# A change to a kernel

A Trainium2 kernel in raw Bass. Each change is traced through the code before it is run; then its result is given, and at the end why.

## The inputs

From the reference program:

~~~python
kernel_name = 'mk_cond_seq_d1_seqx_r2_b22e02'
~~~

The reference program's inputs, by name, type and shape:

~~~text
x: float32 [2, 2048, 576]
cond_1152: float32 [2, 576]
L0_cond_W_qkv: float32 [576, 1728]
L0_cond_b_qkv: float32 [1728]
L0_cond_W_proj: float32 [576, 576]
L0_cond_b_proj: float32 [576]
L0_cond_W_fc1: float32 [576, 2304]
L0_cond_b_fc1: float32 [2304]
L0_cond_W_fc2: float32 [2304, 576]
L0_cond_b_fc2: float32 [576]
L0_cond_W_ada: float32 [576, 3456]
L0_cond_b_ada: float32 [3456]
~~~

## The kernel

This version passes the check below. Parts that the changes do not touch are left out, as marked.

~~~python
from contextlib import ExitStack
import numpy as np
import concourse.bass as bass
from concourse import mybir
F = mybir.dt.float32
R = mybir.dt.float32r
ALU = mybir.AluOpType
ACT = mybir.ActivationFunctionType
AX = mybir.AxisListType
B = 2
L = 2048
C = 576
H = 16
D = 36
# ... lines 15 to 17 left out
SCALE = float(D) ** -0.5
CH = 512
# ... lines 20 to 23 left out
HALF = C // 2
VW = D + 1
NH = B * H
# ... lines 27 to 29 left out
class Scope:
# ... lines 31 to 34 left out
    def ps(self, name, shape):
        return self.ctx.enter_context(self.nc.psum_tensor(f"{self.tag}_{name}", shape, F))
# ... lines 37 to 42 left out
    for kt in range(4):
# ... lines 44 to 47 left out
    for kt in range(4):
        out += [(hh[:, kt, ts], wh[:, kt, ws]), (hh[:, kt, ts], wl[:, kt, ws]), (lo[:, kt, ts], wh[:, kt, ws])]
    return out + [(hh[:, 4, ts], wm[:, ws]), (hh[:, 4, ts], wr[:, ws])]
class GatedWeights:
# ... lines 52 to 73 left out
    def gate(self, e, kt, stg, gt):
        w = stg[kt % 2]
        e.wait_ge(self.ld[kt % 2], (16, 16, 32, 32, 64)[kt])
        e.tensor_tensor(w[:, :], w[:, :], gt[:, self.b, :], ALU.mult).then_inc(self.g, 1)
# ... lines 78 to 87 left out
class Prefetch:
    def __init__(self, S, stg, gt, w, ah, al):
# ... lines 90 to 93 left out
        self.rr = S.sb("rr", [80, HCH, CH], R)
        self.sel = S.sb("sel", [80, KT, 128], R)
        self.gb = S.sb("gb", [128, 2, C])
        self.oi = S.sb("oi", [128, KT, CH])
# ... lines 98 to 101 left out
        self.s_who, self.s_sel, self.s_bc, self.s_gb = S.sem("who"), S.sem("sel"), S.sem("bc"), S.sem("gb")
        self.s_a, self.s_x, self.s_xg = S.sems("a", 2), S.sems("x", 2), S.sem("xg")
        self.s_ta, self.s_u, self.s_ah, self.s_al = S.sem("ta"), S.sem("u"), S.sem("ah"), S.sem("al")
        self.s_rz = S.sem("rz")
        self.s_si, self.s_rc, self.s_rh, self.s_rl, self.s_rr = (S.sem("si"), S.sem("rc"), S.sem("rh"), S.sem("rl"),
                                                                 S.sem("rr"))
# ... lines 108 to 120 left out
    def load_tokens(self, e, c, oi, ot):
        cols = slice(c * CH, (c + 1) * CH)
        e.dma_start(oi[:, 0:4, :], ot[0:512, cols].rearrange("(k p) t -> p k t", p=128)).then_inc(self.s_a[c % 2], 16)
        for r in (0, 64):
            e.dma_start(oi[r:r + 64, 4, :], ot[512:C, cols]).then_inc(self.s_a[c % 2], 16)
# ... lines 126 to 128 left out
    def place(self, e, b, c):
        e.wait_ge(self.s_rl, b + 1)
        rows = slice(c * H, (c + 1) * H)
        e.dma_start(self.rr[0:H, c, :].bitcast(F), self.rh[rows, :].bitcast(F)).then_inc(self.s_rr, 16)
        e.dma_start(self.rr[64:64 + H, c, :].bitcast(F), self.rl[rows, :].bitcast(F)).then_inc(self.s_rr, 16)
class LastTile:
    def __init__(self, src, bias, tf, th, tl, mm, s_mm, s_tf, s_tl, s_qo):
        self.src, self.bias, self.tf, self.th, self.tl = src, bias, tf, th, tl
        self.mm, self.s_mm, self.s_tf, self.s_tl, self.s_qo = mm, s_mm, s_tf, s_tl, s_qo
    def evict(self, e):
        e.wait_ge(self.s_mm, self.mm)
        e.wait_ge(self.s_qo, 32 * (NCH * 5 - 1))
        e.activation(self.tf, self.src, ACT.Identity, bias=self.bias)
        e.activation(self.th[:, :], self.src, ACT.Identity, bias=self.bias).then_inc(self.s_tf, 1)
# ... lines 143 to 153 left out
class LastBlock:
# ... lines 155 to 172 left out
    def store(self, e, ot, sm):
        e.wait_ge(self.s_oc, self.n)
        e.dma_start(ot[C - D:C, T - 512:T], self.oc[0:D, :]).then_inc(self.s_o, 16)
        e.dma_start(sm[H - 1:H, T - 512:T], self.oc[D:D + 1, :]).then_inc(self.s_o, 16)
class Ahead:
    def __init__(self, S, hh, hl, b1, new, kf):
        self.hh, self.hl, self.b1 = hh, hl, b1
        self.oi = S.sb("oi", [128, KT, CH])
# ... lines 181 to 183 left out
        G = FF // 6
# ... lines 185 to 189 left out
        g, kt = divmod(j, KT)
# ... lines 191 to 197 left out
        g, kt = divmod(j, KT)
# ... lines 199 to 229 left out
def program(nc, x, cond, W_qkv, b_qkv, W_proj, b_proj, W_fc1, b_fc1, W_fc2, b_fc2, W_ada, b_ada, out):
    xf = x.rearrange("b l c -> (b l) c")
    of = out.rearrange("b l c -> (b l) c")
    def dram(name, shape):
        return nc.dram_tensor(name, shape, F, kind="Internal").ap()
# ... lines 235 to 245 left out
    with ExitStack() as top:
        P = Scope(nc, top, "g", top)
        ident = P.sb("ident", [128, 128])
# ... lines 249 to 252 left out
        with ExitStack() as late:
            with ExitStack() as both:
                Q = Scope(nc, both, "q", top)
# ... lines 256 to 259 left out
                mx = Q.sb("mx", [128, 16, 4])
                hh0 = Q.sb("hh0", [128, KT, CH], R)
                lo0 = Q.sb("lo0", [128, 4, CH], R)
                nm = Q.sb("nm", [128, 16])
                mh = Q.sb("mh", [16, 128], R)
# ... lines 265 to 281 left out
                with ExitStack() as last:
# ... lines 283 to 286 left out
                    N = Ahead(Scope(nc, late, "n", top, "right"), [hh0, ah0], [lo0, al0],
# ... lines 288 to 294 left out
def phase_qkv(nc, A, ident, adaT, eps, bq, sc, qs0, ks0, qs1, ks1, hh0, lo0, mx, nm, mh, ml, gd, xf, cond, W_ada,
# ... lines 296 to 315 left out
    row = A.sb("row", [2, 640])
    sp = [A.ps(f"sp{i}", [128, 512]) for i in range(2)]
    xn = A.sb("xn", [128, 4, 640])
    st = A.sb("st", [128, 4, 2, 6])
# ... lines 320 to 329 left out
    pt = [pt0, A.ps("pt1", [128, 512])]
# ... lines 331 to 334 left out
    s_cond, s_ident, s_cz = A.sem("cond"), A.sem("ident"), A.sem("cz")
    s_ct, s_sc, s_am0, s_row0 = A.sem("ct"), A.sem("sc"), A.sem("am0"), A.sem("row0")
    s_vhi, s_vlo, s_qhi, s_qlo = A.sem("vhi"), A.sem("vlo"), A.sem("qhi"), A.sem("qlo")
    s_q0, s_q1, s_s, s_mx = A.sem("q0"), A.sem("q1"), A.sem("s"), A.sem("mx")
    s_nm, s_mt, s_mh, s_m = A.sem("nm"), A.sem("mt"), A.sem("mh"), A.sem("m")
    s_bv, s_bn, s_st, s_sd, s_rs, s_xn = (A.sem("bv"), A.sem("bn"), A.sem("st"), A.sem("sd"), A.sem("rs"),
# ... lines 341 to 357 left out
    def high(e, kt, cols, stg, s_w, s_hi):
        e.wait_ge(s_w[kt], (2 if cols is QK else 1) * (16 if kt < 4 else 32))
# ... lines 360 to 375 left out
    def last(c, kind, n):
# ... lines 377 to 394 left out
    def sync(e):
# ... lines 396 to 446 left out
        def first_loads():
# ... lines 448 to 450 left out
            for dst, src, f0, n, r in rows_of(qs0, ks0, qkh, qkl, 0, C):
                e.dma_start(dst[r:r + n, :].bitcast(F), src[f0:f0 + n, 0:L]).then_inc(s_q0, 16)
        def second_loads():
# ... lines 454 to 456 left out
            for dst, src, f0, n, r in rows_of(qs1, ks1, qkh, qkl, D, C + D):
                e.dma_start(dst[r:r + n, :].bitcast(F), src[f0:f0 + n, 0:L]).then_inc(s_q1, 16)
        def max_rows():
            e.wait_ge(s_mh, 1)
            e.dma_start(qs0[108:109, :].bitcast(F), mh[:, :].bitcast(F)).then_inc(s_m, 16)
            e.wait_ge(s_mh, 2)
# ... lines 463 to 509 left out
    def tensor(e):
# ... lines 511 to 540 left out
        def score_max(n):
            h, k = divmod(n, 64)
            qb, k4, q, kk = k // 4, k % 4, (qs0, qs1)[h], (ks0, ks1)[h]
            if n < 2:
                e.wait_ge(s_row, 12)
                e.wait_ge(s_q0, 128)
            else:
                e.wait_ge(s_mx, n - 1)
            if n == 64:
                e.wait_ge(s_mh, 2)
                e.wait_ge(s_q1, 144)
            e.matmul(sp[n % 2][:, :], q[0:108, qb * 128:qb * 128 + 128], kk[0:108, k4 * 512:k4 * 512 + 512],
                     start=True, stop=True).then_inc(s_s, 1)
        def max_rows():
            e.wait_ge(s_nm, 1)
            e.transpose(sp[0][0:16, 0:128], nm[:, :], ident[:, :]).then_inc(s_mt, 1)
# ... lines 557 to 568 left out
        def first_products():
            pairs = [passes_t(wh, wl, wm, wr, hh[0], lo[0], slice(2 * C + u % 2 * HALF, 2 * C + (u % 2 + 1) * HALF),
                              slice(u // 2 * 128, u // 2 * 128 + 128)) for u in range(4)]
            for kt in range(KT):
# ... lines 573 to 579 left out
                for u in range(4):
                    for k in (3 * kt, 3 * kt + 1):
                        w, a = pairs[u][k]
# ... lines 583 to 587 left out
                if kt < 4:
                    e.wait_ge(s_lo, kt + 1)
                    for u in range(4):
                        w, a = pairs[u][3 * kt + 2]
                        e.matmul(pm[u][:, 0:HALF], w, a, start=False, stop=False)
        def idle(n):
            for _ in range(n):
                e.transpose(sp[1][:, 0:128], ident[:, :], ident[:, :])
# ... lines 596 to 606 left out
        def turn_modulation():
            e.wait_ge(s_row0, 7)
            for kt in range(KT):
                ins = e.transpose(sp[0][:, kt * 66:kt * 66 + 66], row0[:, kt * 128:kt * 128 + 128], ident[0:66, 0:66])
# ... lines 611 to 614 left out
        for kt in range(KT):
            ins = e.transpose(cT[:, kt, :], row[:, kt * 128:kt * 128 + 128], ident[0:2, 0:2])
# ... lines 617 to 624 left out
        for c in range(NCH):
            h, l = hh[c % 2], lo[c % 2]
            for k, (kind, n) in enumerate(steps(c)):
                if kind == "qk":
                    vi, p = mod_step(c, n)
                    if vi is not None:
                        modulation(vi, p)
                for m in maxima(c, kind, n):
                    score_max(m)
# ... lines 634 to 639 left out
                elif kind == "qk":
                    product(c, 8 + n, passes(wh, wl, wm, wr, h, l, slice(n * 128, n * 128 + 128), slice(0, CH)),
                            pm[(c * UN + 8 + n) % 4][:, :])
                else:
                    for n2 in range(2):
                        u = 2 * n + n2
                        product(c, u, passes_t(wh, wl, wm, wr, h, l, slice(2 * C + n2 * HALF, 2 * C + (n2 + 1) * HALF),
                                               slice(n * 128, n * 128 + 128)), pm[(c * UN + u) % 4][:, 0:HALF])
# ... lines 648 to 650 left out
    def vector(e):
        def prepare(c, n):
            i = c % 2
            if n < 2:
# ... lines 655 to 657 left out
                for t in range(2 * n, 2 * n + 2):
                    for g in range(2):
                        e.bn_stats(st[:, t, g, :], xin[i][:, t, g * HALF:(g + 1) * HALF]).then_inc(s_bn, 1)
            if n == 1:
                for t in range(4):
                    e.wait_ge(s_bn, 8 * c + 2 * t + 2)
                    e.bn_aggr(mv[:, t, :], st[:, t, :, :]).then_inc(s_st, 1)
                e.wait_ge(s_sd, c + 1)
                e.reciprocal(rs[:, :], sd[:, :]).then_inc(s_rs, 1)
            elif n in (2, 3):
                e.wait_ge(s_rs, c + 1)
                for t in range(2 * n - 4, 2 * n - 2):
                    for a, z, d in ((0, C, 0), (512, C, C)):
                        ins = e.tensor_scalar(xn[:, t, d:d + z - a], xin[i][:, t, a:z], mv[:, t, 0:1], rs[:, t:t + 1],
                                              ALU.subtract, ALU.mult)
# ... lines 673 to 690 left out
        def modulation(vi, p):
            v = VS[vi]
            if p == 3:
# ... lines 694 to 699 left out
                for j in range(2):
                    e.tensor_tensor(row[:, j * HALF:(j + 1) * HALF], sp[j][64 * j:64 * j + 2, 0:HALF],
# ... lines 702 to 704 left out
            elif p == 9 and v in (3, 4):
                e.wait_ge(s_tr, vi)
                e.tensor_scalar(adaT[:, v, :, :].rearrange("p k b -> p (k b)"), sp[0][:, 0:10],
                                1.0 if v == 4 else 0.0, None, ALU.add).then_inc(s_ad, 1)
        def first_modulation():
# ... lines 710 to 715 left out
            turned = sp[0][:, 0:66 * KT].rearrange("p (k r) -> p k r", r=66)
            for v in range(2):
                e.tensor_scalar(adaT[:, v, :, :], turned[:, :, 64 * v:64 * v + 2], 1.0 if v else 0.0, None,
# ... lines 719 to 728 left out
        e.tensor_tensor(sc[:, :, :], cT[:, :, :], rc[:, :, :], ALU.mult).then_inc(s_sc, 1)
# ... lines 730 to 734 left out
        for kt in range(KT):
            low(e, kt, V, sv, s_vhi, s_vlo)
            prepare(0, 5 + kt)
        for c in range(NCH):
            for k, (kind, n) in enumerate(steps(c)):
                if kind == "qk":
                    vi, p = mod_step(c, n)
                    if vi is not None:
                        modulation(vi, p)
                for m in maxima(c, kind, n):
                    e.wait_ge(s_s, m + 1)
# ... lines 746 to 748 left out
                    e.tensor_reduce(mx[:, k4, m % 4:m % 4 + 1], sp[m % 2][:, :], AX.X, ALU.max).then_inc(s_mx, 1)
                if (c, kind, n) == (NCH - 1, "v", 2):
                    e.wait_ge(s_mx, 64)
                    e.tensor_reduce(nm[:, :], mx[:, :, :], AX.X, ALU.max, negate=True).then_inc(s_nm, 1)
                elif (c, kind, n) == (NCH - 1, "qk", 0):
                    e.wait_ge(s_mt, 1)
                    e.tensor_copy(mh[:, :], sp[0][0:16, 0:128]).then_inc(s_mh, 1)
                    e.wait_ge(s_mh, 1)
                    e.tensor_tensor(ml[:, :], sp[0][0:16, 0:128], mh[:, :].bitcast(F), ALU.subtract).then_inc(s_mh, 1)
                if kind == "qk" and not last(c, kind, n):
# ... lines 759 to 761 left out
                elif kind == "v":
                    for n2 in range(2):
# ... lines 764 to 770 left out
                        e.tensor_tensor(vx[c % 2][:, n2 * H // 2:(n2 + 1) * H // 2, n, 0:D],
                                        pm[(c * UN + u) % 4][:, 0:HALF].rearrange("p (h d) -> p h d", d=D),
                                        bv[:, n2 * HALF:(n2 + 1) * HALF].rearrange("p (h d) -> p h d", d=D),
# ... lines 774 to 780 left out
    def scalar(e):
        def prepare(c, n):
            if n == 1:
                e.wait_ge(s_st, 4 * (c + 1))
                e.wait_ge(s_cz, 2)
                e.activation(sd[:, :], mv[:, :, 1], ACT.Sqrt, bias=eps[:, 0:1]).then_inc(s_sd, 1)
            elif 5 <= n < 10:
# ... lines 788 to 795 left out
                if k < 3:
                    e.activation(hh[0][:, kt, :], pt[j][:, :], ACT.Identity, bias=adaT[:, 0, kt, b:b + 1],
                                 scale=adaT[:, 1, kt, b:b + 1]).then_inc(s_hh, 1)
                e.activation(hf[j][:, :], pt[j][:, :], ACT.Identity, bias=adaT[:, 0, kt, b:b + 1],
                             scale=adaT[:, 1, kt, b:b + 1]).then_inc(s_hf, 1)
        e.wait_ge(s_ct, 1)
        e.activation(ex[:, :, :], cT[:, :, :], ACT.Exp, scale=-1.0).then_inc(s_sc, 1)
# ... lines 803 to 811 left out
        for kt in range(KT):
# ... lines 813 to 815 left out
        for c in range(NCH):
            for k, (kind, n) in enumerate(steps(c)):
# ... lines 818 to 820 left out
                elif (c, kind, n) == (NCH - 1, "v", 0):
                    e.activation(ex[:, 0, :], sc[:, 0, :], ACT.Exp)
                if kind == "qk" and not last(c, kind, n):
# ... lines 824 to 833 left out
    def gpsimd(e):
        def ones(i):
            e.memset(vx[i][:, :, :, D:D + 1].rearrange("p h t o -> p (h t) o"), 1.0).then_inc(s_on, 1)
        e.memset(ident[:, :], 0.0).then_inc(s_ident, 1)
        e.wait_ge(s_ident, 1)
        e.affine_select(out=ident[:, :], in_=ident[:, :], compare_op=ALU.not_equal, fill=1.0, base=0,
# ... lines 840 to 854 left out
        block.scalar(scalar)
        block.gpsimd(gpsimd)
    return LastTile(pm[(NCH * UN - 1) % 4][:, :], bq[:, NF - 1:NF], tf[0], th[0], tl[0], NCH * UN, s_mm, s_tf, s_tl, s_qo[0])
def phase_attention(nc, A, W, tile, ident, qs0, ks0, qs1, ks1, mx, nm, mh, ml, gd, W_proj, b_proj, xf, qkh, qkl, vd,
                    ot, sm):
    NB = 3
    NP = 6
    G = NH * 32
    NHB = G // 2
    NBLK = G // 8
    W0 = 24
    LAST = NHB // 2 - 8
    INV = NBLK // 2 + 6
    THERE = 40
    oa = [A.sb(f"oa{i}", [VW, 512]) for i in range(2)]
    ob = [A.sb(f"ob{i}", [VW, 512]) for i in range(2)]
    qs = [qs0, qs1, A.sb("qs2", [128, L], R)]
    ks = [ks0, ks1, A.sb("ks2", [128, L], R)]
    km = [A.sb(f"km{i}", [128, L // 2], R) for i in range(2)]
# ... lines 874 to 931 stand in the diff
    def rows_there(e, h):
        if h:
            e.wait_ge(s_m[h % NB], 32 * (h // NB + (h % NB > 0)))
    def weight(b):
        j, r = divmod(b - W0, 4) if b is not None else (-1, 0)
        return divmod(j, KT) if 0 <= j < 2 * KT and r == 0 else (None, None)
    def before(s, n):
        return None if s.b is None else s.b - n
    def sync(e):
        def load(h):
            i, b, hd = h % NB, h // H, h % H
            sl = slice(b * L, (b + 1) * L)
            if h >= NB:
                e.wait_ge(s_st, 64 * (h - 2))
            if h == H:
                tile.stored(e)
# ... lines 948 to 954 stand in the diff
            e.dma_start(km[h % 2][64:64 + D, :].bitcast(F),
                        qkh[C + hd * D:C + hd * D + D, b * L + L // 2:(b + 1) * L]).then_inc(sem, 16)
        def load_v(h):
            if h > 1:
                e.wait_ge(s_pv, 32 * (h - 1))
            e.dma_start(vs[h % 2][:, :, :].rearrange("p k d -> p (k d)"), vd[h, :, :]).then_inc(s_v[h % 2], 16)
        def max_rows(h):
            i = h % NB
            e.wait_ge(s_mh, 2 * h - 1)
            e.dma_start(qs[i][108:109, :].bitcast(F), mh[:, :].bitcast(F)).then_inc(s_m[i], 16)
            e.wait_ge(s_mh, 2 * h)
            e.dma_start(qs[i][109:110, :].bitcast(F), ml[:, :].bitcast(F)).then_inc(s_m[i], 16)
        load_km(1, s_one)
        load_v(0)
        e.dma_start(ks[2][108:110, :].bitcast(F), ks0[108:110, :].bitcast(F)).then_inc(s_one, 16)
        for b in range(2):
            e.dma_start(W.gt[:, b, :], gd[0, b, :].partition_broadcast(128)).then_inc(W.s_bc, 16)
            e.dma_start(W.gb[:, b, :], b_proj.partition_broadcast(128)).then_inc(W.s_bc, 16)
        tile.store(e, qkh, qkl)
        e.wait_ge(W.s_rz, 1)
        for s in plan:
            i, kt = weight(s.b)
            if i is not None:
# ... lines 978 to 980 left out
            if s.late is not None:
                max_rows(s.late)
            if s.hb < NHB:
                h, r = divmod(s.hb, 16)
                if r == 0 and h + 2 < NH:
                    load(h + 2)
                if r == 4 and h + 1 < NH:
                    load_v(h + 1)
            if s.block is not None:
                h, u = divmod(s.block, 4)
                hd, i = h % H, s.block % 2
                cols = slice((h // H) * L + u * 512, (h // H) * L + u * 512 + 512)
                e.wait_ge(s_oc, s.block + 1)
                e.dma_start(ot[hd * D:hd * D + D, cols], oc[i][0:D, :]).then_inc(s_o[i], 16)
                e.dma_start(sm[hd:hd + 1, cols], oc[i][D:D + 1, :]).then_inc(s_o[i], 16)
# ... lines 996 to 999 left out
                elif s.block == INV + 4:
                    for c in range(HCH):
                        W.place(e, 0, c)
            if s.b == LAST - 2:
                W.load_tokens(e, 0, W.oi, ot)
            elif s.b == LAST + 1:
                e.wait_ge(W.s_sel, 5)
                W.load_x(e, 0, W.x1, xf)
        for i in range(NB):
            e.wait_ge(s_qk[i], 144 * len(range(i, NH, NB)) - (144 if i < 2 else 0))
            e.wait_ge(s_m[i], 32 * len(range(i, NH, NB)) - (32 if i == 0 else 0))
        e.wait_ge(s_one, 32)
        for i in range(2):
            e.wait_ge(s_v[i], 16 * NH // 2)
        e.wait_ge(W.s_a[0], 48)
        e.wait_ge(W.s_x[0], 16)
        e.wait_ge(W.s_bc, 64)
        e.wait_ge(W.s_si, 64)
        e.wait_ge(W.s_rr, 32 * HCH)
# ... lines 1019 to 1040 stand in the diff
                if h == 2:
# ... lines 1042 to 1049 stand in the diff
            if g % 32 == 0:
                e.wait_ge(s_v[h % 2], 16 * (h // 2 + 1))
            if g == 0:
                e.wait_ge(tile.s_tf, NCH * NF)
            elif j == 0:
                e.wait_ge(s_oa, 2 * blk)
            e.wait_ge(s_p, 2 * g + 2)
            for a in range(2):
# ... lines 1058 to 1100 stand in the diff
        def select():
            e.memset(W.sel[:, :, :].bitcast(F), 0.0).then_inc(W.s_sel, 1)
            e.wait_ge(W.s_sel, 1)
            e.wait_ge(W.s_who, 3)
            cols, who = W.sel[:, :, :].rearrange("h k c -> h (k c)"), W.x1[0:H, 0, :]
            for r in (0, 64):
                e.tensor_copy(cols[r:r + H, 0:C], who).then_inc(W.s_sel, 1)
                e.tensor_copy(cols[r:r + H, C:640], who[:, 512:C]).then_inc(W.s_sel, 1)
        for s in plan:
            if s.block is not None:
                i = s.block % 2
                e.wait_ge(s_pv, 8 * (s.block + 1))
                if s.block > 1:
                    e.wait_ge(s_oc, s.block - 1)
# ... lines 1115 to 1124 stand in the diff
                W.invert(e, 0)
            if s.b == LAST:
                select()
# ... lines 1128 to 1142 stand in the diff
                e.wait_ge(s_pv, 8 * (s.block + 1))
# ... lines 1144 to 1154 stand in the diff
            if i is not None:
                W.w[i].high(e, kt, W.stg)
            if s.turn is not None:
                e.wait_ge(W.s_u, s.turn + 1)
                e.activation(W.ah[:, s.turn, :], W.oi[:, s.turn, :], ACT.Copy).then_inc(W.s_ah, 1)
    def gpsimd(e):
        def low(kt):
            e.wait_ge(W.s_ah, kt + 1)
            if kt == 0:
                e.wait_ge(s_st, 64 * (NH - 1))
            if kt < 4:
                e.tensor_tensor(W.al[:, kt, :], W.oi[:, kt, :], W.ah[:, kt, :].bitcast(F), ALU.subtract).then_inc(
                    W.s_al, 1)
            else:
                e.wait_ge(W.s_al, kt)
                e.wait_ge(W.s_xg, 4)
                e.tensor_tensor(W.ah[64:128, kt, :], W.oi[64:128, kt, :], W.ah[64:128, kt, :].bitcast(F),
                                ALU.subtract).then_inc(W.s_al, 1)
                e.wait_ge(W.s_al, KT)
# ... lines 1174 to 1176 left out
        e.memset(W.rr[:, :, :].bitcast(F), 0.0).then_inc(W.s_rz, 1)
# ... lines 1178 to 1183 left out
        e.affine_select(out=who, in_=who, compare_op=ALU.is_ge, fill=0.0, base=0, pattern=[[1, C]],
                        channel_multiplier=-D).then_inc(W.s_who, 1)
        e.wait_ge(W.s_who, 2)
        e.affine_select(out=who, in_=who, compare_op=ALU.is_ge, fill=0.0, base=D - 1, pattern=[[-1, C]],
                        channel_multiplier=D).then_inc(W.s_who, 1)
        e.wait_ge(W.s_bc, 64)
        for b in range(2):
            e.tensor_tensor(W.gb[:, b, :], W.gb[:, b, :], W.gt[:, b, :], ALU.mult).then_inc(W.s_gb, 1)
        e.wait_ge(W.s_gb, 2)
        for s in plan:
            if s.block is not None:
# ... lines 1195 to 1202 left out
            if i is not None:
                W.w[i].gate(e, kt, W.stg, W.gt)
            i, kt = weight(before(s, 2))
            if i is not None:
                W.w[i].low(e, kt, W.stg)
            if s.b is not None and LAST + 2 <= s.b < LAST + 2 + KT:
# ... lines 1209 to 1219 left out
def phase_proj(nc, A, W, rest, first, N, ident, ks0, adaT, eps, gd, xf, ot, sm, W_fc1, b_fc1, hth, htl, hw,
               y1):
    gb, sel = W.gb, W.sel
    oi = [W.oi, N.oi]
# ... lines 1224 to 1228 left out
    st = [A.sb(f"st{i}", [128, 4, 2, 6]) for i in range(2)]
# ... lines 1230 to 1235 left out
    pt = [A.ps(f"pt{i}", [128, 512]) for i in range(4)]
    pm = N.pf
    s_a, s_x, s_xg, s_ta, s_u, s_ah, s_al = W.s_a, W.s_x, W.s_xg, W.s_ta, W.s_u, W.s_ah, W.s_al
    s_y, s_mm, s_x1, s_nb = A.sems("y", 2), A.sem("mm"), A.sem("xa"), A.sem("nb")
    s_bn, s_st, s_sd, s_rs, s_xn = A.sem("bn"), A.sem("st"), A.sem("sd"), A.sem("rs"), A.sem("xn")
# ... lines 1241 to 1243 left out
    def turn(c):
        return [("turn", c, kt) for kt in range(KT)]
# ... lines 1246 to 1258 left out
    def beside(c):
        places = [[] for _ in range(8)]
# ... lines 1261 to 1263 left out
        places[2].append(("load_x", c + 1, 0))
        for n in range(8):
            if c + 1 < NCH and n < 5:
                places[n] += turn(c + 1)[n:n + 1]
# ... lines 1268 to 1290 left out
    slots = [(kind, c * KT + kt) for kind, c, kt in work() if kind in ("turn", "back")]
    place = {k: n for n, k in enumerate(slots)}
    def turned_free(e, kind, k):
        n = place[kind, k] - 4
        if n >= 0:
            was, j = slots[n]
            if was == "turn":
                e.wait_ge(s_u, j + 1)
# ... lines 1299 to 1304 left out
    def ring(c, n):
# ... lines 1306 to 1314 left out
    def sync(e):
        def load(c):
            if c > 1:
                e.wait_ge(s_u, KT * (c - 1))
            W.load_tokens(e, c, oi[c % 2], ot)
# ... lines 1320 to 1326 left out
        for i in range(2):
            e.wait_ge(W.s_o[i], 32 * 2 * NH)
        W.load_sums(e, 1, sm)
        for kind, c, n in work():
            rows = slice(c * CH, (c + 1) * CH)
# ... lines 1332 to 1339 left out
            elif kind == "project" and (c, n) == (HCH - 3, 5):
                e.wait_ge(s_ta, KT * (HCH - 1))
                for n in range(HCH - 1):
                    W.place(e, 1, n)
            elif kind == "project" and (c, n) == (HCH - 2, 5):
                e.wait_ge(W.s_rr, 32 * (2 * HCH - 1))
                e.wait_ge(s_ta, KT * HCH)
                W.place(e, 1, HCH - 1)
            elif kind == "project" and piece(c, n) is not None:
                first.load(e, piece(c, n), W.stg, W_fc1)
            elif kind == "project" and c == SPARE and n < 6:
                e.wait_ge(s_u, KT * NCH)
# ... lines 1352 to 1360 left out
            elif kind == "store":
# ... lines 1362 to 1367 left out
                elif c < SPARE:
                    for kt in (range(3), range(3, KT))[n]:
                        r = 128 if kt < 4 else 64
                        e.wait_ge(s_hf, c * KT + kt + 1)
                        e.dma_start(hw[kt, 0:r, rows], hr[0:r, ring(c, kt), :]).then_inc(s_ho[c % 2], 16)
# ... lines 1373 to 1382 left out
    def tensor(e):
        for kind, c, n in work():
            i, k = c % 2, c * KT + n
            if kind == "turn":
# ... lines 1387 to 1389 left out
                e.matmul(pt[place[kind, k] % 4][:, :], sel[:, n, :], W.rr[:, c % HCH, :], start=True, stop=True).then_inc(
                    s_ta, 1)
            elif kind == "back":
                e.wait_ge(s_xn, 4 * (c + 1))
                turned_free(e, kind, k)
                for t in range(4):
                    ins = e.transpose(pt[place[kind, k] % 4][:, t * 128:t * 128 + 128],
                                      xn[:, t, n * 128:n * 128 + 128], ident[:, :])
                ins.then_inc(s_tb, 1)
            elif kind == "fc1":
# ... lines 1400 to 1405 left out
                if n == 3:
                    pairs = passes(N.wh, N.wl, N.wm, N.wr, N.hh[0], N.hl[0], slice(0, 128), slice(0, CH))
                else:
                    pairs = passes(first.wh, first.wl, first.wm, first.wr, N.hh[0], N.hl[0],
                                   slice(n * 128, n * 128 + 128), slice(0, CH))
                for p, (w, a) in enumerate(pairs):
# ... lines 1412 to 1416 left out
            elif kind == "project":
# ... lines 1418 to 1427 left out
                pairs = passes_t(w.wh, w.wl, w.wm, w.wr, ah[i], al[i], slice(n2 * HALF, (n2 + 1) * HALF),
                                 slice(t * 128, t * 128 + 128))
                for p, (w, a) in enumerate(pairs):
                    ins = e.matmul(pm[m % 4][:, 0:HALF], w, a, start=p == 0, stop=p == 13)
                ins.then_inc(s_mm, 1)
    def vector(e):
        def low_h(c, n):
            oh, ol = N.hh[c % 2], N.hl[c % 2]
            h = pt[place["back", c * KT + n] % 4]
# ... lines 1437 to 1445 left out
        for kind, c, n in work():
            i, k = c % 2, c * KT + n
            if kind == "turn":
                u = pt[place[kind, k] % 4]
                e.wait_ge(s_ta, k + 1)
# ... lines 1451 to 1454 left out
                e.tensor_tensor(af[k % 3][:, :], u[:, :], oi[i][:, n, :], ALU.mult).then_inc(s_u, 1)
            elif kind == "project":
                m, t, cs = 8 * c + n, n // 2, slice(n % 2 * HALF, n % 2 * HALF + HALF)
# ... lines 1458 to 1460 left out
                if c == 0 and n > 4:
                    for q in ((0, 1), (2,), (3,))[n - 5]:
                        W.invert(e, 1, slice(q * 128, q * 128 + 128))
                elif m == 9:
                    W.low(e, 1)
            elif kind == "stats":
                e.wait_ge(s_x1, 8 * c + 2 * n + 2)
                for g in range(2):
                    e.bn_stats(st[i][:, n, g, :], x1[c % 2][:, n, g * HALF:(g + 1) * HALF]).then_inc(s_bn, 1)
                e.wait_ge(s_bn, 8 * c + 2 * n + 2)
                e.bn_aggr(mv[i][:, n, :], st[i][:, n, :, :]).then_inc(s_st, 1)
            elif kind == "rs":
# ... lines 1473 to 1477 left out
                e.scalar_tensor_tensor(nb[i][:, :], mv[i][:, :, 0], -1.0, rs[i][:, :], ALU.mult, ALU.mult).then_inc(s_nb, 1)
# ... lines 1479 to 1497 left out
    def scalar(e):
        def high(c, n):
# ... lines 1500 to 1503 left out
            e.activation(N.hh[c % 2][:, n, :], pt[place["back", k] % 4][:, :], ACT.Copy).then_inc(s_hh, 1)
        rest.evict_odd(e)
        for kind, c, n in work():
# ... lines 1507 to 1516 left out
            elif kind == "turn":
                e.wait_ge(s_u, k + 1)
# ... lines 1519 to 1521 left out
            elif kind == "rs":
                e.wait_ge(s_st, 4 * (c + 1))
# ... lines 1524 to 1532 left out
            elif kind == "back" and c not in (0, SPARE):
                e.wait_ge(s_tb, k + 1)
                ring_free(e, c, n)
                e.activation(hr[:, ring(c, n), :], pt[place[kind, k] % 4][:, :], ACT.Identity,
                             bias=adaT[:, 3, n, b:b + 1], scale=adaT[:, 4, n, b:b + 1]).then_inc(s_hf, 1)
            elif kind == "back":
# ... lines 1539 to 1542 left out
                e.activation(h[:, :], h[:, :], ACT.Identity, bias=adaT[:, 3, n, b:b + 1],
                             scale=adaT[:, 4, n, b:b + 1]).then_inc(s_hf, 1)
# ... lines 1545 to 1548 left out
        for kind, c, n in work():
# ... lines 1550 to 1588 left out
def phase_mlp(nc, A, first, N, gd, hth, htl, hw, y1, y2, of, W_fc1, b_fc1, W_fc2, b_fc2):
# ... lines 1590 to 1643 left out
    def bank(n, f):
        ring = pf + pm if n == 0 else pf[0:1] + pm + pf[1:4]
        return ring[f % 8]
# ... lines 1647 to 1664 left out
    def sync(e):
        def load_w(k):
            src, r0, rows, c0, cols, _, _ = piece(k)
# ... lines 1668 to 1670 left out
            last = (6, 7, 9, 10)[j] if j < 4 else k - 4
            e.wait_ge(s_wlo, last + 1 - DONE)
            for r in range(0, 128, rows):
                e.dma_start(stg[j % 4][r:r + rows, 0:cols], src[r0:r0 + rows, c0:c0 + cols]).then_inc(s_w[j % 4], 16)
# ... lines 1675 to 1703 left out
        for n in range(NN):
# ... lines 1705 to 1710 left out
            src, dst = (y1, y2) if n < NCH else (y2, of)
            for t in range(4):
# ... lines 1713 to 1715 left out
                e.dma_start(yi[y % 2][:, :], src[r0:r0 + 128, :]).then_inc(s_yi[y % 2], 16)
# ... lines 1717 to 1737 left out
    def tensor(e):
        def bank_free(n, f):
            if f >= 8:
                e.wait_ge(s_af, NT * n + f - 8 + 1)
            elif n and 1 <= f < 5:
                e.wait_ge(s_ug, 8 * (n - 1) + 4 + f)
            elif n:
                e.wait_ge(s_af, NT * n)
        def last_products(n):
# ... lines 1747 to 1749 left out
            for f in range(GROUP):
# ... lines 1751 to 1754 left out
                else:
                    e.matmul(bank(n, f)[:, :], w[64:128, c0:c0 + 128], hx[i], start=False, stop=True).then_inc(s_f1, 1)
        for n in range(NN):
# ... lines 1758 to 1762 left out
            for f in range(4 if n == 0 else 0, NT):
# ... lines 1764 to 1768 left out
                if f < 3:
                    pairs = passes(first.wh, first.wl, first.wm, first.wr, hh[i], hl[i],
                                   slice(f * 128, f * 128 + 128), slice(0, CH))
                else:
                    pairs = passes(wh, wl, wm, wr, hh[i], hl[i], slice((f - 3) * 128, (f - 3) * 128 + 128),
# ... lines 1774 to 1800 left out
    def vector(e):
# ... lines 1802 to 1816 left out
        for n in range(NN):
# ... lines 1818 to 1833 left out
            for t in range(4):
                y = 4 * n + t
                for n2 in range(2):
# ... lines 1837 to 1841 left out
                    e.tensor_tensor(ug[m % 2][:, :], pm[m % 4][:, 0:HALF], gt[:, b, cs], ALU.mult).then_inc(s_ug, 1)
# ... lines 1843 to 1884 left out
    def gpsimd(e):
        e.wait_ge(s_c, 64)
        e.wait_ge(s_al, NT)
        for b in range(2):
            e.tensor_tensor(gb[:, b, :], gb[:, b, :], gt[:, b, :], ALU.mult).then_inc(s_gb, 1)
# ... lines 1890 to 1901 left out
def kernel(**inputs):
# ... lines 1903 to 1906 left out
    for name in _INS:
        a = np.ascontiguousarray(inputs[name])
        arrays[f"in_{name}"] = a
        args.append(nc.dram_tensor(f"in_{name}", a.shape, mybir.dt.from_np(a.dtype), kind="ExternalInput").ap())
    args.append(nc.dram_tensor("out_0", (B, L, C), F, kind="ExternalOutput").ap())
# ... lines 1912 to 1914 left out
~~~

## The check

Each version is built for the chip and then run in the instruction-level simulator with its race detector on. The run must end, and the outputs must be finite and agree with the reference within bounds. A version can fail by a data race, a semaphore race, a deadlock, NaN or inf, wrong values, a read of memory that it has not written, or a refusal by the build. The simulator fills memory that was never written with NaN and refuses most reads of bytes that still belong to an earlier tile.

## Change 1, to the kernel above

~~~diff
--- before.py
+++ after.py
@@ -874,58 +874,52 @@
     vs = [A.sb(f"vs{i}", [128, 16, VW]) for i in range(2)]
     pt = [A.sb(f"pt{i}", [128, 1024]) for i in range(NP)]
     oc = W.oc
-    st = [A.ps(f"st{i}", [128, 512]) for i in range(3)]
+    ring = [A.ps(f"st{i}", [128, 512]) for i in range(3)]
     op = A.ps("op", [128, 512])
-    sp2 = [A.ps(f"sp{i}", [128, 1024]) for i in range(2)]
-    sp = [sp2[i // 2][:, i % 2 * 512:i % 2 * 512 + 512] for i in range(4)]
+    ring += [A.ps(f"st{i}", [128, 512]) for i in range(3, 7)]
     s_qk, s_m, s_v, s_o = A.sems("qk", NB), A.sems("m", NB), A.sems("v", 2), W.s_o
     s_one = A.sem("one")
     s_s, s_mx, s_nm, s_mt, s_mh = A.sem("s"), A.sem("mx"), A.sem("nm"), A.sem("mt"), A.sem("mh")
     s_st, s_p, s_pv, s_oa, s_oc = A.sem("st"), A.sem("p"), A.sem("pv"), A.sem("oa"), A.sem("oc")
     class Step:
         pass
-    plan, slots = [], []
+    plan, uses = [], []
+    def use(kind, n):
+        uses.append((kind, n))
+        return len(uses) - 1
     todo = THERE
     for hb in range(NHB + 1):
         s = Step()
         s.hb, s.last = hb, None
         s.b = hb // 2 if hb % 2 == 0 else None
         s.late = plan[-1].last if plan else None
+        s.scores = [(x, use("st", x)) for x in range(4 * hb, 4 * hb + 4 if hb < NHB else 4 * hb)]
         s.units = []
         for _ in range(min(2 if hb else 0, 32 * NH - todo)):
-            s.units.append((todo, len(slots)))
-            slots.append(("mx", todo))
+            m = 2 * (todo - THERE)
+            s.units.append((todo, use("mx", m), use("mx", m + 1)))
             todo += 1
             if todo % 32 == 0:
                 s.last = todo // 32 - 1
-        s.slot = None
-        if s.late is not None:
-            s.slot = len(slots)
-            slots.append(("mh", s.late))
-            X0 = 4 * (hb + 1)
+        s.slot = None if s.late is None else use("mh", s.late)
         s.turn = s.b - LAST - 1 if s.b is not None and LAST < s.b <= LAST + KT else None
+        s.turned = None if s.turn is None else use("turn", s.turn)
         s.now = hb - 1 if hb else None
         s.block = (hb - 5) // 4 if hb > 4 and hb % 4 == 1 else None
         plan.append(s)
-    def slot_free(e, k):
-        if k > 1:
-            kind, n = slots[k - 2]
-            if kind == "mx":
-                e.wait_ge(s_mx, n - THERE + 1)
+    def bank(k):
+        return ring[k % 7]
+    def bank_free(e, k):
+        if k > 6:
+            kind, n = uses[k - 7]
+            if kind == "st":
+                e.wait_ge(s_p, n + 1)
+            elif kind == "mx":
+                e.wait_ge(s_mx, n + 1)
+            elif kind == "mh":
+                e.wait_ge(s_mh, 2 * n)
             else:
-                e.wait_ge(s_mh, 2 * n)
-    spare = 2 * ((len(slots) - 1) % 2)
-    six = [st[(X0 + j) % 3][:, :] for j in range(3)] + [sp[j] for j in range(4) if j != spare]
-    def bank(x):
-        return st[x % 3][:, :] if x < X0 else six[(x - X0) % 6]
-    def bank_free(e, x):
-        if x < X0 + 3:
-            if x > 2:
-                e.wait_ge(s_p, x - 2)
-        elif x < X0 + 6:
-            e.wait_ge(s_mx, 32 * NH - THERE)
-        else:
-            e.wait_ge(s_p, x - 5)
+                e.wait_ge(W.s_u, n + 1)
     def loaded(e, h):
         if h > 1:
             e.wait_ge(s_qk[h % NB], 144 * (h // NB + (h % NB > 1)))
@@ -948,7 +942,7 @@
             for dst, src, f0, n, r in rows_of(qs[i], ks[i], qkh, qkl, hd * D, C + hd * D):
                 e.dma_start(dst[r:r + n, :].bitcast(F), src[f0:f0 + n, sl]).then_inc(s_qk[i], 16)
             if h > 2:
-                e.wait_ge(s_s, 32 * (h - 1) - THERE)
+                e.wait_ge(s_s, 2 * (32 * (h - 1) - THERE))
             load_km(h, s_qk[i])
         def load_km(h, sem):
             b, hd = divmod(h, H)
@@ -1019,22 +1013,23 @@
         for w in W.w:
             w.loaded(e)
     def tensor(e):
-        def score_max(n, slot):
+        def score_max(n, ka, kb):
             h, k = divmod(n, 32)
             qb, c, i = k // 2, k % 2, h % NB
             queries, keys = slice(qb * 128, qb * 128 + 128), slice(c * 512, c * 512 + 512)
             loaded(e, h)
             if n == THERE:
                 e.wait_ge(s_one, 32)
-            slot_free(e, slot)
-            e.matmul(sp[slot % 2 * 2], qs[i][0:D, queries], ks[i][0:D, keys], start=True, stop=True)
-            e.matmul(sp[slot % 2 * 2 + 1], qs[i][64:64 + D, queries], km[h % 2][64:64 + D, keys], start=True,
+            bank_free(e, ka)
+            e.matmul(bank(ka)[:, :], qs[i][0:D, queries], ks[i][0:D, keys], start=True, stop=True).then_inc(s_s, 1)
+            bank_free(e, kb)
+            e.matmul(bank(kb)[:, :], qs[i][64:64 + D, queries], km[h % 2][64:64 + D, keys], start=True,
                      stop=True).then_inc(s_s, 1)
         def max_rows(h, slot):
             e.wait_ge(s_nm, h)
-            slot_free(e, slot)
-            e.transpose(sp[slot % 2 * 2][0:16, 0:128], nm[:, :], ident[:, :]).then_inc(s_mt, 1)
-        def scores_t(x):
+            bank_free(e, slot)
+            e.transpose(bank(slot)[0:16, 0:128], nm[:, :], ident[:, :]).then_inc(s_mt, 1)
+        def scores_t(x, slot):
             h, u, kb = x // 64, (x // 16) % 4, x % 16
             i = h % NB
             if x % 64 == 0:
@@ -1042,8 +1037,8 @@
                     e.wait_ge(s_one, 32)
                 loaded(e, h)
                 rows_there(e, h)
-            bank_free(e, x)
-            e.matmul(bank(x), ks[i][0:110, kb * 128:kb * 128 + 128], qs[i][0:110, u * 512:u * 512 + 512],
+            bank_free(e, slot)
+            e.matmul(bank(slot)[:, :], ks[i][0:110, kb * 128:kb * 128 + 128], qs[i][0:110, u * 512:u * 512 + 512],
                      start=True, stop=True).then_inc(s_st, 1)
         def products(g):
             h, blk, j = g // 32, g // 8, g % 8
@@ -1058,43 +1053,41 @@
                 ins = e.matmul(op[64 * a:64 * a + VW, :], vs[h % 2][:, 2 * j + a, :],
                                pt[g % NP][:, a * 512:a * 512 + 512], start=j == 0, stop=j == 7)
             ins.then_inc(s_pv, 1)
-        def turn(kt):
+        def turn(kt, slot):
             e.wait_ge(W.s_sel, 5)
             e.wait_ge(W.s_rr, 32 * HCH)
-            e.wait_ge(s_mh, 2 * (NH - 1))
-            if kt:
-                e.wait_ge(W.s_u, kt)
-            e.matmul(sp[spare], W.sel[:, kt, :], W.rr[:, 0, :], start=True, stop=True).then_inc(W.s_ta, 1)
+            bank_free(e, slot)
+            e.matmul(bank(slot)[:, :], W.sel[:, kt, :], W.rr[:, 0, :], start=True, stop=True).then_inc(W.s_ta, 1)
         for s in plan:
-            for n, slot in s.units:
-                score_max(n, slot)
-            if s.hb < NHB:
-                for q in range(4):
-                    scores_t(4 * s.hb + q)
+            for x, slot in s.scores:
+                scores_t(x, slot)
+            for u in s.units:
+                score_max(*u)
             if s.late is not None:
                 max_rows(s.late, s.slot)
             if s.turn is not None:
-                turn(s.turn)
+                turn(s.turn, s.turned)
             if s.now is not None:
                 for q in range(2):
                     products(2 * s.now + q)
     def vector(e):
-        def score_max(n, slot):
+        def score_max(n, *slots):
             k = n % 32
-            e.wait_ge(s_s, n - THERE + 1)
             if k < 2:
                 e.wait_ge(s_nm, n // 32 - 1)
-            e.tensor_reduce(mx[:, k // 2, k % 2 * 2:k % 2 * 2 + 2],
-                            sp2[slot % 2][:, :].rearrange("p (a t) -> p a t", a=2), AX.X, ALU.max).then_inc(s_mx, 1)
+            for a in range(2):
+                col = k % 2 * 2 + a
+                e.wait_ge(s_s, 2 * (n - THERE) + a + 1)
+                e.tensor_reduce(mx[:, k // 2, col:col + 1], bank(slots[a])[:, :], AX.X, ALU.max).then_inc(s_mx, 1)
         def row_max(h):
-            e.wait_ge(s_mx, 32 * (h + 1) - THERE)
+            e.wait_ge(s_mx, 2 * (32 * (h + 1) - THERE))
             if h > 1:
                 e.wait_ge(s_mt, h - 1)
             e.tensor_reduce(nm[:, :], mx[:, :, :], AX.X, ALU.max, negate=True).then_inc(s_nm, 1)
         def max_rows(h, slot):
             e.wait_ge(s_mt, h)
             rows_there(e, h - 1)
-            src = sp[slot % 2 * 2][0:16, 0:128]
+            src = bank(slot)[0:16, 0:128]
             e.tensor_copy(mh[:, :], src).then_inc(s_mh, 1)
             e.wait_ge(s_mh, 2 * h - 1)
             e.tensor_tensor(ml[:, :], src, mh[:, :].bitcast(F), ALU.subtract).then_inc(s_mh, 1)
@@ -1115,10 +1108,10 @@
                 e.tensor_copy(ob[i][:, :], op[0:VW, :]).then_inc(s_oa, 1)
             if s.hb == 0:
                 tile.low(e)
-            for n, slot in s.units:
-                score_max(n, slot)
-                if n % 32 == 31:
-                    row_max(n // 32)
+            for u in s.units:
+                score_max(*u)
+                if u[0] % 32 == 31:
+                    row_max(u[0] // 32)
             if s.late is not None:
                 max_rows(s.late, s.slot)
             if s.block == INV:
@@ -1128,15 +1121,15 @@
             if s.turn is not None:
                 e.wait_ge(W.s_ta, s.turn + 1)
                 e.wait_ge(W.s_a[0], 48)
-                e.tensor_tensor(W.oi[:, s.turn, :], sp[spare], W.oi[:, s.turn, :], ALU.mult).then_inc(
+                e.tensor_tensor(W.oi[:, s.turn, :], bank(s.turned)[:, :], W.oi[:, s.turn, :], ALU.mult).then_inc(
                     W.s_u, 1)
     def scalar(e):
-        def exps(x):
+        def exps(x, k):
             g, a = divmod(x, 2)
             e.wait_ge(s_st, x + 1)
             if g >= NP and a == 0:
                 e.wait_ge(s_pv, g - NP + 1)
-            e.activation(pt[g % NP][:, a * 512:a * 512 + 512], bank(x), ACT.Exp, scale=SCALE).then_inc(s_p, 1)
+            e.activation(pt[g % NP][:, a * 512:a * 512 + 512], bank(k)[:, :], ACT.Exp, scale=SCALE).then_inc(s_p, 1)
         for s in plan:
             if s.block is not None:
                 i = s.block % 2
@@ -1144,11 +1137,10 @@
                 if s.block > 1:
                     e.wait_ge(s_oc, s.block - 1)
                 e.activation(oa[i][:, :], op[64:64 + VW, :], ACT.Copy).then_inc(s_oa, 1)
-            if s.hb < NHB:
-                if s.hb == 0:
-                    tile.evict(e)
-                for q in range(4):
-                    exps(4 * s.hb + q)
+            if s.hb == 0:
+                tile.evict(e)
+            for x, slot in s.scores:
+                exps(x, slot)
             if s.block == INV + 1:
                 W.high(e, 0)
             i, kt = weight(before(s, 2))
~~~

### Trace

1. The hunks in order.
- Allocation: `ring` replaces `st`. PSUM is st0..2, `op`, st3..6; `sp2`/`sp` are gone.
- Planning: `uses` and `use()` replace `slots`; `s.scores`, three-field `s.units` and `s.turned` are new. `X0`, `spare` and `six` go.
- `bank`/`bank_free` are now a ring of 7 released by s_p, s_mx, s_mh or W.s_u.
- `load_km` guard: the s_s count doubles.
- Tensor: `score_max` has two banks and two s_s increments; `max_rows`, `scores_t` and `turn` take use numbers; scores now precede units.
- Vector: two reduces per unit, s_mx doubled, in `row_max` too; `max_rows` and the turn multiply use ring banks.
- Scalar: `exps(x, k)` over `s.scores`.

2. PSUM space. Before: 3 + 1 + 2×2 banks = 8. After: 3 + 1 + 4 = 8, each [128, 512] fp32 = 2 KiB. `op` stays fourth. That position matters: `tile.evict` still reads a bank of the earlier phase, and a guard is in `products`: `if g == 0: e.wait_ge(tile.s_tf, NCH * NF)`. This guard protects `op`, whose place is unchanged. The names st0..st6 do not repeat.

3. Constants: NH=32, NHB=512, THERE=40, LAST=248, INV=70. Units run 40..1023, 984 of them, two per step, hb 1..492. Use order within a step is scores, units, mh, turn. The tensor loop runs `scores_t`, `score_max`, `max_rows`, `turn`, the same order, so bank k%7 is written in increasing k.

4. First trips. hb=0: uses 0..3 are x=0..3, with no wait. hb=1: x=4..7 are uses 4..7; use 7 waits on use 0, s_p >= 1. Unit 40 has uses 8 and 9 (mx 0, 1), unit 41 uses 10 and 11. They wait on uses 1..4, that is s_p >= 2, 3, 4, 5.
 Use 11 waits for the exp of x=4, which is in the same step. Can that exp run? `exps(4)` needs s_st >= 5, and that matmul stands earlier in the tensor queue; g=2 < NP, so no s_pv wait. No cycle.
 Use 3 writes the bank after `op` already at hb=0, earlier than the old first write there at hb=1. The tile of the earlier phase sits in the bank guarded by s_tf, not this one. The phase boundary itself is not printed; banks st0..2 were entered there equally early.

5. Middle trip, 8 uses per step. s0, s1, s2 wait on the previous step's s1, s2, s3; s3 on the previous m0; m0..m2 on the previous m1..m3; m3 on the current s0, s_p >= 4hb+1.
 The exp of 4hb has g=2hb and needs s_pv >= 2hb-5; products through step hb-1 have made 2hb-2. If the step carries a block, scalar first waits `s_pv, 8 * (s.block + 1)`: hb=13, block 2, 24, reached by g=22, 23 in step 12. No wait there points ahead of the tensor queue.

6. Are the release counts right? For `st`, s_p >= x+1 and exps go in x order. For `mx`, m = 2*(todo-THERE), release s_mx >= m+1 or m+2; vector does the reduces in that order, one increment each. Unit 40: vector waits s_s >= 1, reduces, then s_s >= 2, reduces. The tensor increments s_s once per matmul, the first before any wait for kb, so vector can free ka independently.

7. mh step. Units of head 1 end at n=63 in hb=12, so `late`=1 at hb=13 with n=1 stored in uses. The tensor waits s_nm >= 1, produced by `row_max(1)` in vector's step 12. That waits `2 * (32 * 2 - 40)` = 48; 24 units give 48. The mh use waits on the current s1; its exp does not depend on mh.
 The next step's m2 waits s_mh >= 2h, after both vector readers (copy, then subtract). Vector needs only s_mt, `rows_there(h-1)` and its own increment. There is no dependence on later tensor work.

8. Does moving scores before units create a cycle at a head change? At hb=16, x=64 waits `rows_there(1)`: 32 on s_m[1]. Sync does `max_rows(1)` in plan step 13 after s_mh 1 and 2 from vector step 13. Units of step 16 are not needed for it. In general `late` for head h is at 16h-3 and the rows are needed at 16h; the gap holds.

9. `load_km(h)`: km[h % 2] was last read by units below 32(h-1), which are 32(h-1)-40 units, two increments each: `2 * (32 * (h - 1) - THERE)`. For h=3 that is 48, reached at hb=12; sync asks at hb=16. An undoubled guard would have raced; this one is doubled. The second increment belongs to the matmul that reads km, and the Trainium skill's tensor-engine page says matmuls complete in program order.

10. mx contents. Old: one reduce wrote two columns. New: `col = k % 2 * 2 + a`, the same columns, out [128,1] from [128,512], legal on VectorE with a single PSUM input. Overwriting mx for a new head waits s_nm >= h-1 at k < 2, before both writes. `row_max` waits for all reduces.

11. Tail. Unit 1023 is in hb=492, late=31 at 493. From 494 each step has 4 uses, plus a turn at hb 498, 500, ..., 506. With s0 of 498 as use i, the turn is i+4 and waits on i-3, an exp in 497. The turn's bank is reused at i+11, s2 of step 500, waiting W.s_u >= 1; vector does it in step 498, ahead of block 124 at 501. Turn 1 at i+13 is reused by i+20 in step 502, and vector multiplies it in step 500. The dropped waits `s_mh, 2 * (NH - 1)` and `W.s_u, kt` are subsumed, since each bank's earlier user is waited for. At hb=512 `s.scores` is empty.

12. Bank conflicts. ka and kb are consecutive uses, hence different banks. This is required: the two matmuls use row starts 0 and 64, and the Trainium skill's PSUM page says different row tiles must not write one bank together. Successive writers of a bank are separated by a reader's semaphore. `products` only touches `op`, whose guards (`s_oa`) are unchanged.

13. Left-out lines in the phase could name `sp` or `slots`; none printed does. Nothing else printed waits on this phase's s_s or s_mx by the old count.

14. Weighing. The riskiest new access is m3 rewriting the bank of the current step's s0; `e.wait_ge(s_p, n + 1)` closes it without a cycle. The doubled counts agree everywhere printed. The forecast is a pass.

Verdict before the run: it passes the check (chance of passing: 88 in 100).

### Result

The version passed the check. It also gave the right result on a Trainium2 chip.

## Why change 1 passed

A near version failed with a data race:

~~~text
PsumBankConflict: PSUM bank conflict (core 0): PE WRITE(b_st0) and the earlier PE WRITE(b_st0) both use PSUM bank 0, partitions 0-31, and nothing orders them: the earlier instruction is PE instruction #2262 and engine PE is only synchronized with PE instructions through #2261. PSUM collision: two Tensor Engine matmuls from different row tiles (stationary operands at SBUF partitions 0 and 64, tiling mode 64x128) write the same PSUM bank quadrant (partitions 0-127 and 0-127) without ordering. The PE array runs different row tiles of one tiling mode concurrently; on trn2 this is NRT error 1004 (PSUM_COLLISION) at 4 or more fp32 columns per matmul and silently wrong sums at 1-2 columns.
[cut]
~~~

From that version to this one (the hunks that bear on the fault; 4 others are left out):

~~~diff
--- before.py
+++ after.py
@@ -1041,12 +1038,7 @@
                 loaded(e, h)
                 rows_there(e, h)
-            qrows = slice(u * 512, u * 512 + 512)
-            ka_rows, kb_rows = slice(kb0 * 128, kb0 * 128 + 128), slice(kb0 * 128 + 128, kb0 * 128 + 256)
-            bank_free(e, ka)
-            e.matmul(bank(ka)[:, :], ks[i][0:64, ka_rows], qs[i][0:64, qrows], start=True, stop=False)
-            bank_free(e, kb)
-            e.matmul(bank(kb)[:, :], ks[i][64:110, kb_rows], qs[i][64:110, qrows], start=True, stop=False)
-            e.matmul(bank(ka)[:, :], ks[i][64:110, ka_rows], qs[i][64:110, qrows], start=False, stop=True).then_inc(s_st, 1)
-            e.matmul(bank(kb)[:, :], ks[i][0:64, kb_rows], qs[i][0:64, qrows], start=False, stop=True).then_inc(s_st, 1)
+            bank_free(e, slot)
+            e.matmul(bank(slot)[:, :], ks[i][0:110, kb * 128:kb * 128 + 128], qs[i][0:110, u * 512:u * 512 + 512],
+                     start=True, stop=True).then_inc(s_st, 1)
         def products(g):
             h, blk, j = g // 32, g // 8, g % 8
~~~

The place easiest to break is two TensorE writes from different row tiles in one PSUM bank. `score_max` issues one matmul on rows `0:D` and one on rows `64:64 + D`, but they go to `bank(ka)` and `bank(kb)`, two consecutive uses of `ring[k % 7]`, hence two banks. A bank's next writer calls `bank_free`, which waits for the reader of the use seven earlier. `scores_t` writes its bank with a single matmul over `ks[i][0:110, ...]`.

The near version split that sum: rows `0:64` and then `64:110` into `bank(ka)`, likewise in reverse into `bank(kb)`, with nothing that waits for a bank's first write before its second; the `bank_free(e, kb)` that stands between the two writes to `bank(ka)` waits only for an earlier reader of the other bank. Its message names two PE writes to `b_st0`, row tiles at partitions 0 and 64, with #2262 not synchronized. The pair is likely the first and third matmuls of a `scores_t` call; the message does not print the later instruction.

The rule is in the message and on the PSUM page, which agree: different row tiles must not write one bank quadrant at the same time. Program order on the queue does not prevent it. The near version's effect on a chip is not run; by that rule its 512-column matmuls would raise error 1004.

The trace in hindsight. The forecast was right. One sentence of step 9 is false: an undoubled `load_km` guard would not have raced. `load(h)` waits earlier on the same queue for `s_st` at `64 * (h - 2)`, whose last matmul is issued in step 16(h-2)-1, after the units of head h-2 end in step 16(h-2)-4, and matmuls complete in program order. Step 12 decided it: distinct banks for the row tiles at 0 and 64, and a reader's semaphore between successive writers of a bank. Recounted and holding: use 11 waits for s_p >= 5, the middle step's m3 for 4hb+1, `row_max(1)` for 48, the turn at i+4 is reused at i+11, and head 31's `late` falls at 493. Steps 2 and 4 place the earlier phase's tile in the bank guarded by s_tf; the full bank layout of that phase is left out, so this was a guess. Step 13 likewise rested on left-out lines. The pass leaves no failure from either doubt in this version.

To carry over. When a change moves or splits TensorE matmuls among PSUM banks, list for each bank the row tile of every writer, and require a wait or an explicit drain between writes to one bank quadrant from different row tiles of one tiling mode; accumulating into the same bank in program order is not enough for them.
